# A change to a kernel

A Trainium2 kernel in raw Bass. Each change is traced through the code before it is run; then its result is given, and at the end why.

## The inputs

From the reference program:

~~~python
kernel_name = 'mk_decoder_preln_d4_seqx_r8_e7a077'
~~~

The reference program's inputs, by name, type and shape:

~~~text
x: float32 [8, 256, 128]
ctx_1024: float32 [8, 256, 128]
mask_Bx1xSxS2_ff0: float32 [8, 1, 256, 256]
L0_attn_w_attn: float32 [384, 128]
L0_attn_b_attn: float32 [384]
L0_attn_la_attn: float32 [32, 128]
L0_attn_lb_attn: float32 [384, 32]
L0_attn_w_proj: float32 [128, 128]
L0_attn_b_proj: float32 [128]
L0_attn_la_proj: float32 [32, 128]
L0_attn_lb_proj: float32 [128, 32]
L0_xattn_Wq: float32 [128, 128]
L0_xattn_bq: float32 [128]
L0_xattn_Wk: float32 [128, 128]
L0_xattn_bk: float32 [128]
L0_xattn_Wv: float32 [128, 128]
L0_xattn_bv: float32 [128]
L0_xattn_Wo: float32 [128, 128]
L0_xattn_bo: float32 [128]
L0_ffn_w_gate: int32 [384, 128]
L0_ffn_w_up: int32 [384, 128]
L0_ffn_w_down: int32 [128, 384]
L1_attn_Wq: float32 [128, 128]
L1_attn_Wk: float32 [128, 128]
L1_attn_Wv: float32 [128, 128]
L1_attn_Wo: float32 [128, 128]
L1_xattn_Wgq: float32 [64, 128]
L1_xattn_bgq: float32 [64]
L1_xattn_Wgk: float32 [64, 128]
L1_xattn_bgk: float32 [64]
L1_xattn_w_gate: float32 []
L1_xattn_b_gate: float32 []
L1_xattn_Wh: float32 [128, 128]
L1_xattn_bh: float32 [128]
L1_ffn_gate_w: float32 [8, 128]
L1_ffn_w1: float32 [8, 128, 512]
L1_ffn_w2: float32 [8, 512, 128]
L2_attn_Wq: float32 [128, 128]
L2_attn_Wk: float32 [128, 128]
L2_attn_Wv: float32 [128, 128]
L2_attn_Wo: float32 [128, 128]
L2_xattn_Wq: float32 [128, 128]
L2_xattn_Wk: float32 [128, 128]
L2_xattn_Wv: float32 [128, 128]
L2_ffn_gate_w: float32 [16, 128]
L2_ffn_w1: float32 [16, 128, 256]
L2_ffn_w2: float32 [16, 256, 128]
L3_xattn_wo_w: float32 [128, 128]
L3_xattn_wo_b: float32 [128]
L3_ffn_router_w: float32 [8, 128]
L3_ffn_expert_gate: float32 [8, 128, 256]
L3_ffn_expert_up: float32 [8, 128, 256]
L3_ffn_expert_down: float32 [8, 256, 128]
L3_ffn_shared_gate: float32 [128, 256]
L3_ffn_shared_up: float32 [128, 256]
L3_ffn_shared_down: float32 [256, 128]
~~~

## The kernel

This version passes the check below. Parts that the changes do not touch are left out, as marked.

~~~python
from contextlib import ExitStack
from dataclasses import dataclass
import numpy as np
import concourse.bass as bass
from concourse import mybir
F32 = mybir.dt.float32
BF16 = mybir.dt.bfloat16
I32 = mybir.dt.int32
ALU = mybir.AluOpType
ACT = mybir.ActivationFunctionType
AX = mybir.AxisListType
P = 128
B, S, D = 8, 256, 128
TPB = S // P
NT = B * TPB
H, HD = 16, 8
VW = HD + 1
BIG = -1.0e30
# ... lines 19 to 22 left out
        self.sem, self.n = sem, n
# ... lines 24 to 34 left out
    def step(self, ins):
        ins.then_inc(self.count.sem, 1)
        self.k += 1
        self.eng.wait_ge(self.count.sem, self.count.now(self.b, self.k))
# ... lines 39 to 54 left out
        def sb(name, shape, dt=F32):
            return ctx.enter_context(nc.sbuf_tensor(name, shape, dt))
# ... lines 57 to 65 left out
        self.ident = sb("ident", [P, P])
# ... lines 67 to 72 left out
def layernorm_scales(nc, mem, name, sem):
    with nc.Block() as block:
        @block.scalar
        def _(act):
            act.preload_act_table_set("natural_log_exp_and_others")
            nc.scalar.activation(mem.lnv[:], mem.mv[:, :, 1], ACT.Ln, bias=mem.eps[:]).then_inc(sem, 1)
            act.wait_ge(sem, 1)
            nc.scalar.activation(mem.rstd[:], mem.lnv[:], ACT.Exp, scale=-0.5).then_inc(sem, 1)
# ... lines 81 to 109 left out
def load_and_turn(nc, mem, w, dram):
    with ExitStack() as ctx:
        sems = ctx.enter_context(Semaphores(nc))
        def sb(name, shape, dt=F32):
            return ctx.enter_context(nc.sbuf_tensor(name, shape, dt))
        def sem(name):
            return sems(name)
# ... lines 117 to 133 left out
        loaded, first, casts = sem("weights_loaded"), sem("x_loaded"), sem("dequantized")
# ... lines 135 to 182 left out
        with nc.Block() as block:
            @block.sync
            def _(sp):
                for dst, src in firsts:
                    sp.dma_start(dst, src).then_inc(first, 16)
# ... lines 188 to 192 left out
            def _(pool):
                steps = Chain(pool, Count(built, 0))
                nc.gpsimd.iota(lane[:], pattern=[[0, P]], base=0, channel_multiplier=1).then_inc(lanes, 1)
                for dst in (mem.ident, mem.identb):
                    steps.step(nc.gpsimd.memset(dst[:], 0.0))
                    steps.step(nc.gpsimd.affine_select(out=dst[:], in_=dst[:], compare_op=ALU.not_equal, fill=1.0,
                                                       base=0, pattern=[[-1, P]], channel_multiplier=1))
                steps.step(nc.gpsimd.memset(w["causal"][:], 0.0))
                steps.step(nc.gpsimd.affine_select(out=w["causal"][:], in_=w["causal"][:], compare_op=ALU.is_ge,
                                                   fill=BIG, base=0, pattern=[[-1, P]], channel_multiplier=1))
                steps.step(nc.gpsimd.memset(w["strict"][:], 0.0))
                steps.step(nc.gpsimd.affine_select(out=w["strict"][:], in_=w["strict"][:], compare_op=ALU.is_gt,
                                                   fill=BIG, base=0, pattern=[[1, P]], channel_multiplier=-1))
# ... lines 206 to 213 left out
                steps.step(nc.gpsimd.affine_select(out=tri[half:P, 1, 3 * half:S], in_=tri[half:P, 1, 3 * half:S],
                                                   compare_op=ALU.is_ge, fill=BIG, base=0, pattern=[[-1, half]],
                                                   channel_multiplier=1))
                for dst in (w["sel"][:],):
                    steps.step(nc.gpsimd.memset(dst, 0.0))
                    for off in (0, 32):
                        steps.step(nc.gpsimd.affine_select(out=dst, in_=dst, compare_op=ALU.not_equal, fill=1.0,
                                                           base=-off, pattern=[[-1, H], [0, P]], channel_multiplier=1))
                steps.step(nc.gpsimd.memset(w["rows"][:], 1.0))
                steps.step(nc.gpsimd.affine_select(out=w["rows"][:], in_=w["rows"][:], compare_op=ALU.is_ge, fill=0.0, base=0,
                                                   pattern=[[-HD, H]], channel_multiplier=1))
                steps.step(nc.gpsimd.affine_select(out=w["rows"][:], in_=w["rows"][:], compare_op=ALU.is_ge, fill=0.0,
                                                   base=HD - 1, pattern=[[HD, H]], channel_multiplier=-1))
                steps.step(nc.gpsimd.memset(w["neg_ones"][:], -1.0))
                steps.step(nc.gpsimd.memset(w["neg_tri"][:], -1.0))
                steps.step(nc.gpsimd.affine_select(out=w["neg_tri"][:], in_=w["neg_tri"][:], compare_op=ALU.is_ge,
                                                   fill=0.0, base=0, pattern=[[-1, P]], channel_multiplier=1))
                steps.step(nc.gpsimd.memset(w["ones"][:], 1.0))
                steps.step(nc.gpsimd.memset(w["earlier"][:], 1.0))
                steps.step(nc.gpsimd.affine_select(out=w["earlier"][:], in_=w["earlier"][:], compare_op=ALU.is_gt,
                                                   fill=0.0, base=0, pattern=[[1, P]], channel_multiplier=-1))
                steps.step(nc.gpsimd.memset(mem.ones_row[:], 1.0))
                steps.step(nc.gpsimd.memset(mem.eps[:], EPS))
                steps.step(nc.gpsimd.iota(w["desc_int"][:], pattern=[[-1, 16]], base=16, channel_multiplier=0))
                steps.step(nc.gpsimd.memset(w["nm"][:], 0.0))
                steps.step(nc.gpsimd.memset(w["causal_f"][:], 0.0))
# ... lines 240 to 245 stand in the diff
                pe.wait_ge(built, 4)
                pe.wait_ge(loaded, 16 * len(loads))
                for i, (src, dst) in enumerate(turns):
# ... lines 249 to 254 left out
                    nc.tensor.transpose(psum[i % rings][0:src.shape[1], 0:r], src, mem.ident[0:r, 0:r]).then_inc(turned, 1)
# ... lines 256 to 260 left out
            def _(act):
                for i, (src, dst) in enumerate(turns):
                    if i % 2 == 0:
                        act.wait_ge(turned, i + 1)
                        nc.scalar.copy(dst, psum[i % rings][0:src.shape[1], 0:src.shape[0]]).then_inc(moved_act, 1)
            @block.vector
            def _(dve):
# ... lines 268 to 279 left out
                dve.wait_ge(first, 16)
# ... lines 281 to 284 left out
                for j in range(3):
                    nc.vector.tensor_scalar(ffn_nat[:, j, :], ffn_int[:, j, :], float(np.float32(1.0 / 127.0)), None,
                                            ALU.mult).then_inc(casts, 1)
# ... lines 288 to 325 left out
def multi_head(nc, mem, w, name, *, wq=None, wq_rot=None, wk=None, wk_rot=None, wv=None, wo, bq=None, bk=None, bv=None,
               bo=None, cross=False, lower=True, mask=None, dram_mask=None, scale=1.0, stick=False, relu=False):
    KEYS = (P, S) if lower else (S, S)
    FIRST = (0, P) if lower else (0, 0)
    AT = (0, S)
    WIDTH = S + S - FIRST[1]
    RING, LAG = 4, 3
    QUADS = H // 4
    rope = wq_rot is not None
    with ExitStack() as ctx:
        sems = ctx.enter_context(Semaphores(nc))
        def sb(n, shape, dt=F32):
            return ctx.enter_context(nc.sbuf_tensor(f"{name}_{n}", shape, dt))
# ... lines 339 to 350 left out
        probs = sb("probs", [P, RING, 2 * S])
        rec, y, yT = sb("rec", [P, TPB, H, 1]), sb("y", [P, TPB, D]), sb("yT", [P, S])
# ... lines 353 to 358 left out
        psT, psQ, psK, psO = ps("psT"), ps("psQ"), ps("psK"), ps("psO")
        bank = [ps(f"bank{i}") for i in range(RING)]
        O = psO[:, 0:TPB * H * VW].rearrange("p (t h e) -> p t h e", t=TPB, h=H)
# ... lines 362 to 369 left out
        s_proj, s_q, s_k, s_v = count("projected"), count("q_ready"), count("k_ready", H), count("v_ready")
        s_score, s_max = count("scores_done", H), count("max_done", H)
        s_mturned, s_nm = count("max_turned"), count("neg_max_ready")
        s_logit, s_prob, s_pv = count("logits_done", H), count("probs_ready", H), count("pv_done", H)
        s_y, s_yturned, s_yT, s_out, s_x = (count("y_ready"), count("y_turned"), count("yT_ready"),
# ... lines 375 to 377 left out
        s_z, s_min, s_act, s_ln = count("z_copied", H), count("z_clamped", QUADS), count("exp_done", QUADS), count("ln_done", QUADS)
# ... lines 379 to 381 left out
        with nc.Block() as block:
# ... lines 383 to 571 left out
            def _(act):
# ... lines 573 to 575 left out
                def keep_h(b):
                    act.wait_ge(s_hturned.sem, s_hturned.now(b, 1))
                    nc.scalar.copy(hT[:], pair[0]).then_inc(s_hT.sem, 1)
                def batch(b, final):
                    if wq is not None and not rope:
# ... lines 581 to 584 left out
                        nc.scalar.mul(qT[:], psQ[:, 0:S], scale if stick else 1.0).then_inc(s_q.sem, 1)
                    if stick:
                        for c in range(QUADS):
                            d = soft[:, 4 * c:4 * c + 4, :]
                            act.wait_ge(s_min.sem, s_min.now(b, c + 1))
                            nc.scalar.activation(d, d, ACT.Exp).then_inc(s_act.sem, 1)
                            act.wait_ge(s_act.sem, s_act.now(b, c + 1))
                            nc.scalar.activation(d, d, ACT.Ln, bias=1.0).then_inc(s_ln.sem, 1)
                    if dram_mask is not None:
                        act.wait_ge(s_mt.sem, s_mt.now(b, 1))
                        act.wait_ge(s_sum.sem, s_sum.before(b, H))
                        nc.scalar.copy(mcol[:], psQ[:]).then_inc(s_mcol.sem, 1)
                    for g in range(H):
# ... lines 598 to 600 left out
                        act.wait_ge(s_pv.sem, s_pv.now(b, g - RING + 1))
                        nc.scalar.activation(probs[:, g % RING, 0:WIDTH], src[:, 0:WIDTH], ACT.Exp,
                                             scale=1.0 if stick else scale
# ... lines 604 to 611 left out
                    act.wait_ge(s_out.sem, s_out.before(b, 1))
                    nc.scalar.copy(yT[:], turned_y).then_inc(s_yT.sem, 1)
# ... lines 614 to 616 left out
            def _(dve):
# ... lines 618 to 622 left out
                def keys_and_values(b, steps):
# ... lines 624 to 638 left out
                    dve.wait_ge(s_pv.sem, s_pv.before(b, H))
# ... lines 640 to 645 left out
                    nc.vector.tensor_copy(v[:, :, :, 0:HD], source).then_inc(s_v.sem, 1)
# ... lines 647 to 649 left out
                    for g in range(H):
                        nc.vector.tensor_scalar(kTm[:, g, :], keys, w["rows"][:, g:g + 1], None, ALU.mult).then_inc(s_k.sem, 1)
                def batch(b, final):
                    steps.batch(b)
                    if stick:
                        for c in range(QUADS + 1):
# ... lines 656 to 662 left out
                            if c > 0:
                                dve.wait_ge(s_ln.sem, s_ln.now(b, c))
# ... lines 665 to 697 left out
                    dve.wait_ge(s_pv.sem, s_pv.now(b, H))
                    side = y[:].rearrange("p t (h e) -> p t h e", h=H)
                    if stick:
# ... lines 701 to 703 left out
                        nc.vector.tensor_tensor(side, side, O[:, :, :, 0:HD], ALU.add).then_inc(s_y.sem, 1)
                    else:
                        steps.step(nc.vector.reciprocal(rec[:], O[:, :, :, HD:VW]))
                        dve.wait_ge(s_yturned.sem, s_yturned.before(b, 1))
                        nc.vector.tensor_tensor(side, O[:, :, :, 0:HD], rec[:].to_broadcast([P, TPB, H, HD]),
                                                ALU.mult).then_inc(s_y.sem, 1)
                    if not final and not rope:
                        keys_and_values(b + 1, steps)
                    dve.wait_ge(s_out.sem, s_out.now(b, 1))
# ... lines 713 to 716 left out
                    nc.vector.tensor_tensor(tile2(mem.x, b), tile2(mem.x, b), add, ALU.add).then_inc(s_x.sem, 1)
                    if not final and rope:
                        keys_and_values(b + 1, steps)
                    dve.wait_ge(s_x.sem, s_x.now(b, 1))
# ... lines 721 to 724 left out
                first = Chain(dve, Count(first_chain, 0))
                normalize(nc, mem, dve, first, 0, h).then_inc(s_h.sem, 1)
                keys_and_values(0, first)
# ... lines 728 to 731 left out
    cross: object
    far: object
    scores: tuple
# ... lines 735 to 741 stand in the diff
        sems = ctx.enter_context(Semaphores(nc))
        def sb(n, shape, dt=F32):
            return ctx.enter_context(nc.sbuf_tensor(f"{name}_{n}", shape, dt))
        def ps(n):
            return ctx.enter_context(nc.psum_tensor(f"{name}_{n}", [P, 512], F32))
        def sem(n):
            return sems(f"{name}_{n}")
        h = sb("h", [P, TPB, D])
        hT = sb("hT", [P, 2, S])
# ... lines 751 to 767 stand in the diff
        s_q, s_qT, s_k, s_kT = sem("q_projected"), sem("qT_ready"), sem("k_projected"), sem("kT_ready")
        s_qm, s_km = sem("q_masked"), sem("k_masked")
        s_vp, s_v = sem("v_projected"), sem("v_ready")
# ... lines 771 to 785 stand in the diff
                    for j in range(4):
                        last = nc.gpsimd.tensor_scalar(dst[:, b % 3, j, :], src[:, b % 3, :], w["rows4"][:, j:j + 1], None, ALU.mult)
                    last.then_inc(done, 1)
                def keep_x(b):
                    pool.wait_ge(s_bias_kept, 1)
                    pool.wait_ge(s_h, b + 1)
                    at = mem.x[:, b * TPB:(b + 1) * TPB, :]
                    nc.gpsimd.tensor_tensor(at, at, out_bias[:].unsqueeze(1).to_broadcast([P, TPB, D]), ALU.add).then_inc(s_biased, 1)
                for b in range(B):
                    if rope:
                        pool.wait_ge(s_rq, b + 1)
                        if b >= 3:
                            pool.wait_ge(s_fill, FILLS * (b - 2))
                        nc.gpsimd.tensor_tensor(qT[:, b % 3, :], turned[:, 0, :], turned[:, 1, :], ALU.add).then_inc(s_qT, 1)
                        pool.wait_ge(s_rk, b + 1)
                        if b >= 3:
                            pool.wait_ge(s_lf, FILLS * (b - 2))
                        nc.gpsimd.tensor_tensor(kT[:, b % 3, :], turned[:, 2, :], turned[:, 3, :], ALU.add).then_inc(s_kT, 1)
                    variants(kT, km, b, [(s_kT, b + 1)] + ([(s_fill, FILLS * (b - 2))] if b >= 3 else []), s_km)
                    variants(qT, qm, b, [(s_qT, b + 1)] + ([(s_lf, FILLS * (b - 2))] if b >= 3 else []), s_qm)
                    if biased:
# ... lines 807 to 817 stand in the diff
                        pe.wait_ge(s_rk if rope else s_kT, b)
                    for t in range(TPB):
                        last = nc.tensor.transpose(psM[:, t * P:(t + 1) * P], h[:, t, :], mem.ident[:])
# ... lines 821 to 823 left out
                def queries(b):
                    pe.wait_ge(s_hT, b + 1)
                    nc.tensor.matmul(psM[:, 0:S], wq, hT[:, b % 2, :], start=True, stop=True)
                    if rope:
                        nc.tensor.matmul(psM[:, S:2 * S], wq_rot, hT[:, b % 2, :], start=True, stop=True).then_inc(s_q, 1)
                    else:
                        nc.tensor.matmul(psM[:, S:2 * S], wk, source(b), start=True, stop=True).then_inc(s_q, 1)
                def keys(b):
                    pe.wait_ge(s_rq, b + 1)
# ... lines 833 to 839 stand in the diff
                    if b >= 2:
                        pe.wait_ge(s_nm, b - 1)
                        if b >= 3:
                            pe.wait_ge(s_x, b - 2)
                    pe.wait_ge(s_hT, b + 1)
                    src = source(b)
                    for t in range(TPB):
                        last = nc.tensor.matmul(psN[:, t * P:(t + 1) * P], src[:, t * P:(t + 1) * P], wv, start=True, stop=True)
                    last.then_inc(s_vp, 1)
                def fill(b, r, k):
                    i = FILLS * b + 3 * r + k
# ... lines 851 to 854 left out
                    rows = slice(32 * g, 32 * g + 32)
                    nc.tensor.matmul(psS[i % 2][:], qT[rows, b % 3, t * P:(t + 1) * P], km[rows, b % 3, :, u * P:(u + 1) * P],
                                     start=True, stop=True).then_inc(s_fill, 1)
                def logits(b, r, k):
# ... lines 859 to 861 left out
                    rows = slice(32 * r, 32 * r + 32)
# ... lines 863 to 868 left out
                def shift(b, r, k):
                    rows = slice(32 * r, 32 * r + 32)
# ... lines 871 to 874 left out
                    else:
                        for a in range(4):
                            nc.tensor.matmul(psL[k][:, a * P:(a + 1) * P], w["sel4"][rows, a, :], nm[rows, P:S],
                                             start=False, stop=False, skip_group_check=True)
                def hide(k):
                    if k < 2:
                        at = psL[k][:].rearrange("p (a q) -> p a q", a=2)
                        two = mem.identb[:].unsqueeze(1).to_broadcast([P, 2, P])
                        last = nc.tensor.matmul(at[:, :, 0:P], mask.near, two, start=False, stop=True, skip_group_check=True)
                        if mask.cross is not None:
                            last = nc.tensor.matmul(at[:, :, P:S], mask.cross, two, start=False, stop=True, skip_group_check=True)
                    else:
                        last = nc.tensor.matmul(psL[k][:], mask.far, mem.identb[:].unsqueeze(1).to_broadcast([P, 4, P]),
                                                start=False, stop=True, skip_group_check=True)
                    last.then_inc(s_lf, 1)
                def weigh(b, r):
# ... lines 891 to 904 stand in the diff
                    pe.wait_ge(s_v, min(b + 2, B))
                    if b >= 2:
                        pe.wait_ge(s_x, b - 1)
# ... lines 908 to 926 stand in the diff
                    if rope:
                        keys(b)
                    values(b)
                pe.wait_ge(s_km, 1)
                for r in range(4):
                    for k in range(3):
                        fill(0, r, k)
                turn_max(0)
                for b in range(B):
                    ahead = b + 1 < B
                    for r in range(4):
# ... lines 938 to 948 left out
                        if ahead:
                            fill(b + 1, r, 1)
                        logits(b, r, 2)
                        shift(b, r, 1)
                        if ahead:
                            fill(b + 1, r, 2)
# ... lines 955 to 959 left out
                        elif b > 0:
                            weigh(b - 1, 3)
                        if r == 0 and b + 2 < B:
# ... lines 963 to 969 stand in the diff
                            if b > 0:
                                project(b - 1)
                            if b + 2 < B and rope:
                                keys(b + 2)
                        if r == 3:
                            if b + 2 < B:
                                values(b + 2)
# ... lines 977 to 990 stand in the diff
                        act.wait_ge(s_vp, b - 1)
                    nc.scalar.copy(hT[:, b % 2, :], psM[:, 0:S]).then_inc(s_hT, 1)
                def keep_qk(b):
                    act.wait_ge(s_q, b + 1)
                    if b >= 3:
                        act.wait_ge(s_fill, FILLS * (b - 2))
                        act.wait_ge(s_lf, FILLS * (b - 2))
                        act.wait_ge(s_qm, b - 2)
                        act.wait_ge(s_km, b - 2)
                    for dst, at, bias, done in ((qT, psM[:, 0:S], bq, s_qT), (kT, psM[:, S:2 * S], bk, s_kT)):
                        if bias is None:
# ... lines 1002 to 1012 stand in the diff
                        keep_qk(b)
                for b in range(B):
                    for r in range(4):
                        for k in range(3):
                            i = FILLS * b + 3 * r + k
                            act.wait_ge(s_lf, i + 1)
# ... lines 1019 to 1037 stand in the diff
                    xb = mem.x[:, b * TPB:(b + 1) * TPB, :]
                    mean = mem.mv[:, b * TPB:(b + 1) * TPB, 0:1].to_broadcast([P, TPB, D])
                    rstd = mem.rstd[:, b * TPB:(b + 1) * TPB].unsqueeze(2).to_broadcast([P, TPB, D])
                    steps.step(nc.vector.tensor_tensor(h[:], xb, mean, ALU.subtract))
                    nc.vector.tensor_tensor(h[:], h[:], rstd, ALU.mult).then_inc(s_h, 1)
                def rotate(b):
                    dve.wait_ge(s_q, b + 1)
                    if b >= 1:
                        dve.wait_ge(s_qT, b)
                    nc.vector.tensor_tensor(turned[:, 0:2, :], psM[:].rearrange("p (a s) -> p a s", a=2), w["rope"][:],
                                            ALU.mult).then_inc(s_rq, 1)
                def rotate_keys(b):
                    dve.wait_ge(s_k, b + 1)
                    if b >= 1:
                        dve.wait_ge(s_kT, b)
                    nc.vector.tensor_tensor(turned[:, 2:4, :], psM[:].rearrange("p (a s) -> p a s", a=2), w["rope"][:],
                                            ALU.mult).then_inc(s_rk, 1)
                def keep_v(b):
# ... lines 1056 to 1063 stand in the diff
                    dve.wait_ge(s_fill, i + 1)
                    if k == 0:
                        if b >= 1 and r == 0:
# ... lines 1067 to 1070 left out
                    at = psS[i % 2][:].rearrange("p (j n) -> p j n", j=4)
                    if mask.scores[k] is None:
                        nc.vector.tensor_reduce(dst, at, AX.X, ALU.max).then_inc(s_red, 1)
# ... lines 1074 to 1076 left out
                    steps.step(nc.vector.tensor_tensor(masked[:].rearrange("p (j n) -> p j n", j=4), at,
                                                       mask.scores[k].unsqueeze(1).to_broadcast([P, 4, P]), ALU.add))
                    nc.vector.tensor_reduce(dst, masked[:].rearrange("p (j n) -> p j n", j=4), AX.X, ALU.max).then_inc(s_red, 1)
                def gather_max(b):
                    dve.wait_ge(s_red, FILLS * (b + 1))
                    steps.step(nc.vector.tensor_tensor(mx[:, 1, :, 0:4], part[:, 0, :, :], part[:, 1, :, :], ALU.max))
                    nc.vector.tensor_copy(mx[:, :, :, 4:8], mx[:, :, :, 0:4]).then_inc(s_mx, 1)
                def negate(b):
                    dve.wait_ge(s_mxt, b + 1)
                    steps.step(nc.vector.tensor_scalar(hi[:], psN[:, 0:S], -1.0, None, ALU.mult))
                    steps.step(nc.vector.tensor_scalar(hil[:], hi[:], w["low4"][:, 0:1], None, ALU.mult))
                    if b >= 1:
# ... lines 1089 to 1100 stand in the diff
                    dve.wait_ge(s_out, b + 1)
                    xb = mem.x[:, b * TPB:(b + 1) * TPB, :]
                    nc.vector.tensor_tensor(xb, xb, psN[:, 0:S].rearrange("p (t d) -> p t d", t=TPB), ALU.add).then_inc(s_x, 1)
                    dve.wait_ge(s_x, b + 1)
# ... lines 1105 to 1111 left out
                for b in range(2):
                    next_h(b + 1)
                    if rope:
                        rotate(b)
# ... lines 1116 to 1122 left out
                for b in range(B):
                    ahead = b + 1 < B
                    for r in range(4):
# ... lines 1126 to 1135 stand in the diff
                            if b + 2 < B and rope:
                                rotate_keys(b + 2)
                        if r == 3:
# ... lines 1139 to 1146 left out
                divide(B - 1)
                settle_x(B - 1)
def single_head(nc, mem, w, name, kind):
    gnosis, causal, dilated = kind == "gnosis", kind == "causal", kind == "dilated"
    KEYS = (P, S) if causal else (S, S)
    SC = float(D) ** -0.5
    with ExitStack() as ctx:
        sems = ctx.enter_context(Semaphores(nc))
        def sb(n, shape, dt=F32):
            return ctx.enter_context(nc.sbuf_tensor(f"{name}_{n}", shape, dt))
# ... lines 1157 to 1164 left out
        if gnosis:
            gT, sig, mixed = sb("gT", [GN, 2, S]), sb("tanh", [P, TPB, S]), sb("mixed", [P, TPB, S])
            y, yT = sb("y", [P, TPB, D]), sb("yT", [P, S])
        mx, neg, total, rec = sb("mx", [P, TPB, 1]), sb("neg", [P, TPB]), sb("total", [P, TPB]), sb("rec", [P, TPB])
        e, eT = sb("e", [P, TPB, S]), sb("eT", [P, TPB, S])
        psT, psQ, psV, psS, psG, psE, psO, psY = (ps(n) for n in ("psT", "psQ", "psV", "psS", "psG", "psE", "psO", "psY"))
# ... lines 1171 to 1175 left out
        s_eturned, s_eT, s_pv = count("e_turned"), count("eT_ready"), count("pv_done")
        s_y, s_yturned, s_yT, s_out, s_x = (count(n) for n in ("y_ready", "y_turned", "yT_ready", "out_done", "x_done"))
        chain = count("dve_chain", 8 + 2 * gnosis + dilated)
        layernorm_scales(nc, mem, name, scales)
        with nc.Block() as block:
# ... lines 1181 to 1190 left out
            def _(pe):
# ... lines 1192 to 1217 left out
                def batch(b, final):
# ... lines 1219 to 1225 left out
                    for t in range(TPB):
                        at = psS[:, t * S:t * S + KEYS[t]]
                        last = nc.tensor.matmul(at, qT[:, t * P:(t + 1) * P], kT[:, 0:KEYS[t]], start=True, stop=gnosis,
                                                skip_group_check=True)
# ... lines 1230 to 1258 left out
                    if gnosis:
                        pe.wait_ge(s_y.sem, s_y.before(b, 1))
                    else:
                        pe.wait_ge(s_x.sem, s_x.before(b, 1))
# ... lines 1263 to 1267 left out
                    last.then_inc(s_pv.sem, 1)
                    if not final and dilated:
                        turn(b + 1)
                    if gnosis:
                        pe.wait_ge(s_y.sem, s_y.now(b, 1))
                        pe.wait_ge(s_x.sem, s_x.before(b, 1))
# ... lines 1274 to 1277 left out
                        pe.wait_ge(s_yT.sem, s_yT.now(b, 1))
# ... lines 1279 to 1284 left out
                        last.then_inc(s_out.sem, 1)
# ... lines 1286 to 1295 left out
                def keep_h(b):
                    act.wait_ge(s_hturned.sem, s_hturned.now(b, 1))
                    act.wait_ge(s_score.sem, s_score.before(b, 1))
                    nc.scalar.copy(hT[:], psT[:, 0:S]).then_inc(s_hT.sem, 1)
# ... lines 1300 to 1398 left out
def normalize_and_turn(nc, mem, w, name, hT, h_all=None, router=None):
    with ExitStack() as ctx:
        sems = ctx.enter_context(Semaphores(nc))
        def sb(n, shape, dt=F32):
            return ctx.enter_context(nc.sbuf_tensor(f"{name}_{n}", shape, dt))
# ... lines 1404 to 1406 left out
        psT = ctx.enter_context(nc.psum_tensor(f"{name}_psT", [P, 512], F32))
# ... lines 1408 to 1475 left out
def turn_scaled(nc, mem, w, name, h_all, score, hsT):
    with ExitStack() as ctx:
# ... lines 1478 to 1481 left out
        psT = ctx.enter_context(nc.psum_tensor(f"{name}_psX", [P, 512], F32))
# ... lines 1483 to 1508 left out
def experts(nc, mem, w, name, members, func, gates=None, stats=True):
# ... lines 1510 to 1517 left out
        def sb(n, shape, dt=F32):
            return ctx.enter_context(nc.sbuf_tensor(f"{name}_{n}", shape, dt))
# ... lines 1520 to 1618 left out
def route_expert_choice(nc, mem, w, name, logits, gates, E, keep):
    with ExitStack() as ctx:
        sems = ctx.enter_context(Semaphores(nc))
        def sb(n, shape, dt=F32):
            return ctx.enter_context(nc.sbuf_tensor(f"{name}_{n}", shape, dt))
        def sem(n):
            return sems(f"{name}_{n}")
        R = B * E
        mx, total = sb("mx", [P, NT, 1]), sb("total", [P, NT, 1])
        ex, ready = sb("exp", [P, NT, E]), sb("probs", [P, TPB, B, E])
        rows, left = sb("rows", [R, S]), [sb(f"left{i}", [R, S]) for i in range(2)]
# ... lines 1630 to 1634 left out
        with nc.Block() as block:
            @block.vector
            def _(dve):
# ... lines 1638 to 1649 left out
                at = rows
                for i in range(keep // 8):
                    steps.step(nc.vector.max(best[:], at[:]))
                    steps.step(nc.vector.match_replace(left[i % 2][:], best[:], at[:], -1.0))
                    at = left[i % 2]
# ... lines 1655 to 1660 left out
            def _(act):
                act.wait_ge(chain, 2)
                nc.scalar.activation(ex[:], ex[:], ACT.Exp).then_inc(e_done, 1)
# ... lines 1664 to 1681 left out
def route_top2(nc, mem, w, name, logits, gates, E, capacity):
    with ExitStack() as ctx:
        sems = ctx.enter_context(Semaphores(nc))
        def sb(n, shape, dt=F32):
            return ctx.enter_context(nc.sbuf_tensor(f"{name}_{n}", shape, dt))
        def sem(n):
            return sems(f"{name}_{n}")
        wide = [P, NT, E]
        probs, rest, equal, count = sb("probs", wide), sb("rest", wide), sb("equal", wide), sb("count", wide)
# ... lines 1691 to 1696 left out
        with nc.Block() as block:
            @block.scalar
            def _(act):
                nc.scalar.activation(probs[:], logits[:], ACT.Exp, scale=-1.0).then_inc(e_done, 1)
# ... lines 1701 to 1703 left out
                nc.tensor.matmul(psR[:, 0, :, :], w["earlier"][:], count[:], start=True, stop=True)
# ... lines 1705 to 1729 left out
def route_top1(nc, mem, w, name, logits, gates, score, E):
    with ExitStack() as ctx:
        sems = ctx.enter_context(Semaphores(nc))
        def sb(n, shape, dt=F32):
            return ctx.enter_context(nc.sbuf_tensor(f"{name}_{n}", shape, dt))
        def sem(n):
            return sems(f"{name}_{n}")
        top, key, equal = sb("top", [P, NT, 1]), sb("key", [P, NT, 1]), sb("equal", [P, NT, E])
        chain, e_done = sem("chain"), sem("exp_done")
        with nc.Block() as block:
# ... lines 1740 to 1747 left out
            def _(act):
                act.wait_ge(chain, 1)
                nc.scalar.activation(score[:], top[:, :, 0], ACT.Exp, scale=-1.0).then_inc(e_done, 1)
def decoder(nc, dram, out):
    with ExitStack() as ctx:
        def sb(name, shape, dt=F32):
            return ctx.enter_context(nc.sbuf_tensor(name, shape, dt))
        mem = Mem(nc, ctx)
# ... lines 1756 to 1763 left out
        w["rope"] = sb("rope_cos_sin", [P, 2, S])
# ... lines 1765 to 1774 left out
        w["strict"] = sb("strict", [P, P], BF16)
        w["offset"] = sb("offset", [P, P], I32)
        w["sel"], w["nm"] = sb("sel", [P, H, P], BF16), sb("neg_max", [P, S], BF16)
# ... lines 1778 to 1783 stand in the diff
        w["late"] = ctx.enter_context(nc.semaphore("experts_loaded"))
        load_and_turn(nc, mem, w, dram)
        at, af, tb, tf = w["causal"][:], w["causal_f"][:], w["trinity"], w["trinity_f"]
        causal = Hidden(at, None, at, (af, None, af))
        trinity = Hidden(tb[:, 0, 0:P], tb[:, 1, 0:P], tb[:, 1, P:S], (tf[:, 0, 0:P], tf[:, 1, 0:P], tf[:, 1, P:S]))
        qk = float(HD) ** -0.5
        W0 = w["L0_attn_w_attn"]
        quad_heads(nc, mem, w, "L0a", wq=W0[:, 0:P], wk=W0[:, P:2 * P], wv=W0[:, 2 * P:3 * P], wo=w["L0_attn_w_proj"][:],
                   bq=0, bk=1, bv=2, bo=3, mask=causal, scale=qk)
        quad_heads(nc, mem, w, "L0x", wq=w["L0_xattn_Wq"][:], wk=w["L0_xattn_Wk"][:], wv=w["L0_xattn_Wv"][:],
                   wo=w["L0_xattn_Wo"][:], bq=3, bk=4, bv=5, bo=7, cross=True, mask=trinity, scale=qk)
# ... lines 1795 to 1797 left out
        multi_head(nc, mem, w, "L1a", wq=w["L1_attn_Wq"][:], wk=w["L1_attn_Wk"][:], wv=w["L1_attn_Wv"][:],
                   wo=w["L1_attn_Wo"][:], scale=qk, stick=True)
# ... lines 1800 to 1865 left out
~~~

## The check

Each version is built for the chip and then run in the instruction-level simulator with its race detector on. The run must end, and the outputs must be finite and agree with the reference within bounds. A version can fail by a data race, a semaphore race, a deadlock, NaN or inf, wrong values, a read of memory that it has not written, or a refusal by the build. The simulator fills memory that was never written with NaN and refuses most reads of bytes that still belong to an earlier tile.

## Change 1, to the kernel above

~~~diff
--- before.py
+++ after.py
@@ -240,6 +240,16 @@
                 steps.step(nc.gpsimd.affine_select(out=w["causal_f"][:], in_=w["causal_f"][:], compare_op=ALU.is_ge,
                                                    fill=BIG, base=0, pattern=[[-1, P]], channel_multiplier=1))
                 steps.step(nc.gpsimd.tensor_copy(w["trinity_f"][:], tri[:]))
+                steps.step(nc.gpsimd.memset(w["place"][:], 0.0))
+                for a in range(2):
+                    for r in range(2):
+                        at = w["place"][:, a, :].rearrange("p (j r e) -> p j r e", j=4, r=2)[:, :, r, 0:HD]
+                        steps.step(nc.gpsimd.affine_select(out=at, in_=at, compare_op=ALU.not_equal, fill=1.0, base=-64 * a - 32 * r,
+                                                           pattern=[[-HD, 4], [-1, HD]], channel_multiplier=1))
+                steps.step(nc.gpsimd.memset(w["spread"][:], 0.0))
+                at = w["spread"][:].rearrange("p (i e) -> p i e", e=16)
+                steps.step(nc.gpsimd.affine_select(out=at, in_=at, compare_op=ALU.not_equal, fill=1.0, base=-HD,
+                                                   pattern=[[-16, 8], [0, 16]], channel_multiplier=1))
                 w["built"] = steps.k
             @block.tensor
             def _(pe):
@@ -735,7 +745,7 @@
 def quad_heads(nc, mem, w, name, *, wq, wk, wv, wo, wq_rot=None, wk_rot=None, bq=None, bk=None, bv=None, bo=None,
                cross=False, mask, scale):
     KINDS = ((0, 0), (1, 0), (1, 1))
-    FILLS = 12
+    FILLS, SLOT = 12, 36
     rope = wq_rot is not None
     biased = bo is not None
     with ExitStack() as ctx:
@@ -751,17 +761,18 @@
         qT, kT = sb("qT", [P, 3, S]), sb("kT", [P, 3, S])
         qm, km = sb("qm", [P, 3, 4, S]), sb("km", [P, 3, 4, S])
         turned = sb("roped", [P, 4, S]) if rope else None
-        v = sb("v", [P, 3, TPB, H, VW])
+        v = sb("v", [P, 3, TPB * H * SLOT])
         mx, part = sb("mx", [P, TPB, 4, 32]), sb("mx_part", [P, 2, 4, 4])
         masked = sb("masked", [P, 512])
         hi, hil, nm = sb("max_hi", [P, S], BF16), sb("max_hi_low", [P, S], BF16), sb("neg_max", [P, S], BF16)
         probs = sb("probs", [P, 2, 3, 512])
-        rec, y, yT = sb("rec", [P, TPB, H, 1]), sb("y", [P, TPB, D]), sb("yT", [P, S])
+        raw, rec, yT = sb("raw", [P, 2, S]), sb("rec", [P, 2, S]), sb("yT", [P, 2, S])
+        wo_rows = sb("wo_rows", [P, 2, P])
         out_bias = sb("out_bias", [P, D]) if biased else None
         psS = [ps("psS0"), ps("psS1")]
         psL = [ps("psLA"), ps("psLB"), ps("psLC")]
         psO, psM, psN = ps("psO"), ps("psM"), ps("psN")
-        O = psO[:, 0:TPB * H * VW].rearrange("p (t h e) -> p t h e", t=TPB, h=H)
+        O = psO[:].rearrange("p (a q) -> p a q", a=2)
         scales, consts = sem("scales"), sem("consts")
         s_bias, s_bias_kept, s_biased = sem("bias_row"), sem("bias_kept"), sem("x_biased")
         s_h, s_turn, s_hT = sem("h_ready"), sem("h_turned"), sem("hT_ready")
@@ -771,15 +782,20 @@
         s_fill, s_red = sem("scores_filled"), sem("scores_reduced")
         s_mx, s_mxt, s_nm = sem("max_ready"), sem("max_turned"), sem("neg_max_ready")
         s_lf, s_prob, s_pv = sem("logits_filled"), sem("probs_ready"), sem("pv_done")
-        s_y, s_yt, s_yT, s_out, s_x = sem("y_ready"), sem("y_turned"), sem("yT_ready"), sem("out_done"), sem("x_done")
+        s_raw, s_den, s_ln, s_rec = sem("raw_ready"), sem("sums_spread"), sem("log_ready"), sem("reciprocal_ready")
+        s_yT, s_out, s_x = sem("yT_ready"), sem("out_done"), sem("x_done")
         s_rq, s_rk = sem("q_roped"), sem("k_roped")
         chain = sem("dve_chain")
         layernorm_scales(nc, mem, name, scales)
         with nc.Block() as block:
             @block.gpsimd
             def _(pool):
-                nc.gpsimd.memset(v[:], 1.0).then_inc(consts, 1)
+                nc.gpsimd.memset(v[:], 0.0).then_inc(consts, 1)
                 nc.gpsimd.memset(mx[:], 0.0).then_inc(consts, 1)
+                pool.wait_ge(consts, 2)
+                for i in range(3):
+                    at = v[:, i, :].rearrange("p (g e) -> p g e", e=SLOT)
+                    nc.gpsimd.memset(at[:, :, HD:VW], 1.0).then_inc(consts, 1)
                 def variants(src, dst, b, used, done):
                     for sm, value in used:
                         pool.wait_ge(sm, value)
@@ -807,11 +823,14 @@
                         keep_x(b)
             @block.tensor
             def _(pe):
+                def out_rows():
+                    for a in range(2):
+                        last = nc.tensor.matmul(psN[:, (a + 1) * P:(a + 2) * P], w["place"][:, a, :], wo, start=True, stop=True)
+                    last.then_inc(s_bias, 1)
                 def out_bias_row():
-                    pe.wait_ge(consts, 2)
                     nc.tensor.matmul(psN[:, 0:D], mem.ones_row[0:1, 0:P], mem.bias[0:1, bo, :], start=True, stop=False)
                     nc.tensor.matmul(psN[:, 0:D], w["bias_cols"][:, bv:bv + 1].to_broadcast([P, P]), wo, start=False,
-                                     stop=True).then_inc(s_bias, 1)
+                                     stop=True)
                 def turn(b):
                     pe.wait_ge(s_h, b + 1)
                     if b >= 1:
@@ -833,7 +852,7 @@
                     nc.tensor.matmul(psM[:, 0:S], wk, hT[:, b % 2, :], start=True, stop=True)
                     nc.tensor.matmul(psM[:, S:2 * S], wk_rot, hT[:, b % 2, :], start=True, stop=True).then_inc(s_k, 1)
                 def values(b):
-                    if b == 0 and biased:
+                    if b == 0:
                         pe.wait_ge(s_bias_kept, 1)
                     if b == 1:
                         pe.wait_ge(s_v, 1)
@@ -891,14 +910,21 @@
                     pe.wait_ge(s_prob, FILLS * b + 3 * r + 3)
                     pe.wait_ge(s_v, b + 1)
                     if r == 0 and b >= 1:
-                        pe.wait_ge(s_y, b)
-                    for j in range(4):
-                        g = 4 * r + j
-                        first = probs[:, r % 2, j // 2, (j % 2) * S:(j % 2) * S + S]
-                        low = probs[:, r % 2, 2, j * P:(j + 1) * P]
-                        nc.tensor.matmul(O[:, 0, g, :], first[:, 0:P], v[:, b % 3, 0, g, :], start=True, stop=True)
-                        nc.tensor.matmul(O[:, 1, g, :], first[:, P:S], v[:, b % 3, 0, g, :], start=True, stop=False)
-                        last = nc.tensor.matmul(O[:, 1, g, :], low, v[:, b % 3, 1, g, :], start=False, stop=True)
+                        pe.wait_ge(s_raw, b)
+                    a, odd = divmod(r, 2)
+                    for t in range(TPB):
+                        for j in range(4):
+                            g = 4 * r + j
+                            at = (t * H + g) * SLOT - 16 * odd
+                            rows = slice(32 * j, 32 * j + 32)
+                            if t == 0:
+                                nc.tensor.matmul(O[rows, a, :], v[:, b % 3, at:at + 32],
+                                                 probs[:, r % 2, j // 2, (j % 2) * S:(j % 2) * S + S],
+                                                 start=odd == 0, stop=False, skip_group_check=True)
+                            else:
+                                last = nc.tensor.matmul(O[rows, a, P:S], v[:, b % 3, at:at + 32],
+                                                        probs[:, r % 2, 2, j * P:(j + 1) * P],
+                                                        start=False, stop=odd == 1, skip_group_check=True)
                     last.then_inc(s_pv, 1)
                 def turn_max(b):
                     pe.wait_ge(s_mx, b + 1)
@@ -908,19 +934,20 @@
                     for t in range(TPB):
                         last = nc.tensor.transpose(psN[:, t * P:(t + 1) * P], mx[:, t, :, :].rearrange("p r c -> p (r c)"), mem.ident[:])
                     last.then_inc(s_mxt, 1)
-                def turn_y(b):
-                    pe.wait_ge(s_y, b + 1)
+                def spread_sums(b):
+                    pe.wait_ge(s_raw, b + 1)
                     pe.wait_ge(s_nm, min(b + 2, B))
-                    for t in range(TPB):
-                        last = nc.tensor.transpose(psN[:, t * P:(t + 1) * P], y[:, t, :], mem.ident[:])
-                    last.then_inc(s_yt, 1)
+                    nc.tensor.matmul(psN[:], w["spread"][:], raw[:], start=True, stop=True).then_inc(s_den, 1)
                 def project(b):
                     pe.wait_ge(s_yT, b + 1)
                     for t in range(TPB):
-                        last = nc.tensor.matmul(psN[:, t * P:(t + 1) * P], yT[:, t * P:(t + 1) * P], wo, start=True, stop=True)
+                        for a in range(2):
+                            last = nc.tensor.matmul(psN[:, t * P:(t + 1) * P], yT[:, a, t * P:(t + 1) * P], wo_rows[:, a, :],
+                                                    start=a == 0, stop=a == 1)
                     last.then_inc(s_out, 1)
                 if biased:
                     out_bias_row()
+                out_rows()
                 for b in range(2):
                     turn(b)
                     queries(b)
@@ -963,7 +990,7 @@
                             turn(b + 2)
                         if r == 1:
                             if b > 0:
-                                turn_y(b - 1)
+                                spread_sums(b - 1)
                             if b + 2 < B:
                                 queries(b + 2)
                         if r == 2:
@@ -977,14 +1004,15 @@
                             if ahead:
                                 turn_max(b + 1)
                 weigh(B - 1, 3)
-                turn_y(B - 1)
+                spread_sums(B - 1)
                 project(B - 1)
             @block.scalar
             def _(act):
                 act.preload_act_table_set("natural_log_exp_and_others")
+                act.wait_ge(s_bias, 1)
                 if biased:
-                    act.wait_ge(s_bias, 1)
-                    nc.scalar.copy(out_bias[:], psN[:, 0:D]).then_inc(s_bias_kept, 1)
+                    nc.scalar.copy(out_bias[:], psN[:, 0:D])
+                nc.scalar.copy(wo_rows[:], psN[:, P:3 * P].rearrange("p (a n) -> p a n", a=2)).then_inc(s_bias_kept, 1)
                 def keep_h(b):
                     act.wait_ge(s_turn, b + 1)
                     if b >= 2:
@@ -1002,11 +1030,18 @@
                             nc.scalar.copy(dst[:, b % 3, :], at).then_inc(done, 1)
                         else:
                             nc.scalar.activation(dst[:, b % 3, :], at, ACT.Identity, bias=w["bias_cols"][:, bias:bias + 1]).then_inc(done, 1)
-                def keep_y(b):
-                    act.wait_ge(s_yt, b + 1)
+                def keep_raw(b):
+                    act.wait_ge(s_pv, 4 * (b + 1))
                     if b >= 1:
-                        act.wait_ge(s_out, b)
-                    nc.scalar.copy(yT[:], psN[:, 0:S]).then_inc(s_yT, 1)
+                        act.wait_ge(s_yT, b)
+                    nc.scalar.copy(raw[:], O).then_inc(s_raw, 1)
+                def invert(b):
+                    act.wait_ge(s_den, b + 1)
+                    if b >= 1:
+                        act.wait_ge(s_yT, b)
+                    nc.scalar.activation(rec[:], psN[:].rearrange("p (a q) -> p a q", a=2), ACT.Ln).then_inc(s_ln, 1)
+                    act.wait_ge(s_ln, b + 1)
+                    nc.scalar.activation(rec[:], rec[:], ACT.Exp, scale=-1.0).then_inc(s_rec, 1)
                 for b in range(2):
                     keep_h(b)
                     if not rope:
@@ -1019,19 +1054,23 @@
                             if 4 * b + r >= 2:
                                 act.wait_ge(s_pv, 4 * b + r - 1)
                             nc.scalar.activation(probs[:, r % 2, k, :], psL[k][:], ACT.Exp, scale=scale).then_inc(s_prob, 1)
-                        if r == 0 and b + 2 < B:
-                            keep_h(b + 2)
+                        if r == 0:
+                            if b > 0:
+                                keep_raw(b - 1)
+                            if b + 2 < B:
+                                keep_h(b + 2)
                         if r == 1:
                             if b > 0:
-                                keep_y(b - 1)
+                                invert(b - 1)
                             if b + 2 < B and not rope:
                                 keep_qk(b + 2)
-                keep_y(B - 1)
+                keep_raw(B - 1)
+                invert(B - 1)
             @block.vector
             def _(dve):
                 steps = Chain(dve, Count(chain, 0))
                 dve.wait_ge(scales, 2)
-                dve.wait_ge(consts, 2)
+                dve.wait_ge(consts, 5)
                 def next_h(b):
                     if b >= 1:
                         dve.wait_ge(s_turn, b)
@@ -1056,8 +1095,8 @@
                     dve.wait_ge(s_vp, b + 1)
                     if b >= 3:
                         dve.wait_ge(s_pv, 4 * (b - 2))
-                    nc.vector.tensor_copy(v[:, b % 3, :, :, 0:HD], psN[:, 0:S].rearrange("p (t h e) -> p t h e", t=TPB, h=H)
-                                          ).then_inc(s_v, 1)
+                    nc.vector.tensor_copy(v[:, b % 3, :].rearrange("p (g e) -> p g e", e=SLOT)[:, :, 0:HD],
+                                          psN[:, 0:S].rearrange("p (g e) -> p g e", e=HD)).then_inc(s_v, 1)
                 def reduce(b, r, k):
                     i = FILLS * b + 3 * r + k
                     g = (r + 2) % 4
@@ -1089,12 +1128,10 @@
                         dve.wait_ge(s_lf, FILLS * b)
                     nc.vector.scalar_tensor_tensor(nm[:], psN[:, 0:S], -1.0, hil[:], ALU.mult, ALU.subtract).then_inc(s_nm, 1)
                 def divide(b):
-                    dve.wait_ge(s_pv, 4 * (b + 1))
-                    steps.step(nc.vector.reciprocal(rec[:], O[:, :, :, HD:VW]))
+                    dve.wait_ge(s_rec, b + 1)
                     if b >= 1:
-                        dve.wait_ge(s_yt, b)
-                    nc.vector.tensor_tensor(y[:].rearrange("p t (h e) -> p t h e", h=H), O[:, :, :, 0:HD],
-                                            rec[:].to_broadcast([P, TPB, H, HD]), ALU.mult).then_inc(s_y, 1)
+                        dve.wait_ge(s_out, b)
+                    nc.vector.tensor_tensor(yT[:], raw[:], rec[:], ALU.mult).then_inc(s_yT, 1)
                 def settle_x(b):
                     if biased:
                         dve.wait_ge(s_biased, b + 1)
@@ -1126,10 +1163,11 @@
                         for k in range(3):
                             if ahead:
                                 reduce(b + 1, r, k)
-                        if r == 0 and b > 0:
-                            divide(b - 1)
-                        if r == 1 and b + 2 < B and rope:
-                            rotate(b + 2)
+                        if r == 1:
+                            if b > 0:
+                                divide(b - 1)
+                            if b + 2 < B and rope:
+                                rotate(b + 2)
                         if r == 2:
                             if b > 0:
                                 settle_x(b - 1)
@@ -1778,6 +1816,7 @@
         w["rows"] = sb("head_rows", [P, H])
         w["rows4"], w["low4"], w["sel4"] = sb("quad_rows", [P, 4]), sb("low_rows", [P, 1]), sb("quad_sel", [P, 4, P], BF16)
         w["bias_cols"] = sb("bias_columns", [P, 6])
+        w["place"], w["spread"] = sb("place_rows", [P, 2, P]), sb("spread_sums", [P, P])
         w["causal_f"], w["trinity_f"] = sb("causal_f", [P, P]), sb("trinity_f", [P, TPB, S])
         w["neg_tri"], w["neg_ones"], w["ones"], w["earlier"] = (sb(n, [P, P]) for n in ("neg_tri", "neg_ones", "ones", "earlier"))
         w["desc"], w["desc_int"] = sb("desc", [P, 16]), sb("desc_int", [P, 16], I32)
~~~

### Trace

1. Hunks in order.
 - Pool builds `place` [P,2,P] and `spread` [P,P].
 - `SLOT`=36; `v` becomes [P,3,1152]; `raw`, `rec`, `yT` become [P,2,S]; `wo_rows` is added; `O` is now psO as [P,2,256].
 - `s_y`/`s_yt` are replaced by `s_raw`, `s_den`, `s_ln`, `s_rec`.
 - Pool zeroes `v` and sets ones; `consts` reaches 5.
 - PE gains `out_rows` (psN 128:384); the bias row loses its inc and its wait; `values(0)` always waits `s_bias_kept`.
 - `weigh` writes O transposed in quadrants. `turn_y` becomes `spread_sums` (all of psN). `project` sums two halves.
 - ACT gains `keep_raw` and `invert`. DVE's `keep_v` and `divide` change, and `divide` moves from r=0 to r=1.
 - The decoder allocates `place` and `spread`.

2. Does `place` hold the right permutation? Heads are g=4(2a+r)+j, so the source row is 8g+e = 64a+32r+8j+e. The select sets 1 where p-64a-32r-8j-e=0, at column 32j+16r+e. That matches. `spread` gets 1 at p=16i+8 for columns 16i..16i+15. Every select follows a memset through `steps.step`. The old block ends before use.

3. Do the windows into `v` hold only the intended head? For even r, g=0, t=0: at=0, slot positions 0..31, values at 0..7, one at 8, zeros after. For r=1, j=0, g=4: at=144-16=128, which covers positions 20..35 of slot 3 (zeros) and 0..15 of slot 4, so values land on output rows 16..23 and the sum on row 24. The last, t=1, g=15: 1116-16=1100 to 1132, inside 1152. `keep_v` writes 0:8 of each slot only, so the ones and zeros survive.

4. Who orders the fills of `v`? Pool waits `consts` 2 after both memsets, then adds three incs. DVE waits 5 before any `keep_v`, and PE reads `v` only after `s_v`. The wait on `consts` removed from PE is covered by that chain. The bias row itself reads `ones_row`, `bias`, `bias_cols` and `wo`, none of them guarded by `consts`.

5. Can `start` in psO destroy a partial sum? The Trainium skill's PSUM page says a first matmul clears bits of the whole bank over the quadrants written, not data. r=0 starts quadrant j once at t=0, the t=1 matmul and r=1 accumulate on columns 0:256. r=2 starts again for columns 256:512, when half 0 is complete and needs no more accumulation. r=3 accumulates. Each j has its own quadrant, with 32 output rows at partitions 0/32/64/96. All 128 rows are written, with zeros in spare rows. The shape is lhsT [128,32], rhs [128,256], out [32,256]: legal.

6. Values downstream: `spread_sums` gives each 16-row group its sum, so Ln has a positive input in every row, spare ones included. Exp(-ln) gives the reciprocal. The row e=8 becomes 1 and meets a zero row in `wo_rows`. Projection adds a=0 and a=1 in one group. Only ACT and DVE read PSUM. The maths closes.

7. `wo_rows` and bias: `s_bias` sits on the last of the PE matmuls, which complete in program order. ACT copies both pieces, incrementing `s_bias_kept` on the later one; its queue is FIFO. PE's `values(0)` waits that value, covering the later reads of `wo_rows` and the reuse of psN.

8. The SBUF buffers. `raw`: `keep_raw(b)` waits `s_yT` b, after `divide(b-1)`, which itself follows the PE read through `s_den` and `s_rec`. `rec`: same wait; Exp waits `s_ln`. `yT`: `divide(b)` waits `s_out` b. psO: `weigh(b,0)` waits `s_raw` b. All closed.

9. Is there a cycle? At trip b, PE weighs (b-1,3) at r=0, ACT copies raw after the r=0 exps, PE spreads at r=1, ACT inverts after the r=1 exps, DVE divides after reducing (b+1,1), PE projects at r=2. Each step needs only an earlier one in these orders. No cycle is visible.

10. psN, middle trip b=3. `turn_max(3)` is read by `negate(3)` (`s_nm` 4); `spread_sums(2)` waits `s_raw` 3 and `s_nm` 4. Ln reads; `project(2)` waits `s_yT` 3, after that read. `settle_x(2)` reads and raises `s_x` to 3; `values(5)` waits `s_x` 3, then `turn_max(4)` waits `s_v` 6 and `s_x` 3. So the next spread is behind `settle_x(2)`. Trip b=6: no `values(8)`, but `turn_max(7)` waits `s_x` 6, after `settle_x(5)`. Closed.

11. psN, last trip b=7. At r=2 `project(6)` writes psN 0:256 (`s_out` 7), and DVE's `settle_x(6)` reads psN and raises `s_x` to 7. At r=3 `b + 2 < B` and `ahead` are both false, so neither `values` nor `turn_max` runs. PE then issues `weigh(7,3)` and `spread_sums(7)`, which overwrites the whole bank. What orders that write after the DVE read?
 - `s_nm` min(9,8)=8 comes from `negate(7)`, before `settle_x(6)`.
 - `s_raw` 8 comes from ACT `keep_raw(7)`, which waits `s_pv` 32 and `s_yT` 7. `s_yT` 7 is `divide(6)`, issued by DVE at r=1, before `settle_x(6)` at r=2.
 - `weigh(7,3)` waits `s_prob` 96 and `s_v` 8, neither later than `settle_x(6)`.

12. Did the old code have the link? `turn_y(7)` waited `s_y` 8, raised by `divide(7)`, issued by DVE after `settle_x(6)`. The change moves this signal to ACT and drops that DVE order. The printed `settle_x` waits for `s_out` and, when biased, Pool's `s_biased`, so it may lag. Left-out waits in `logits` and `shift` are unseen, but no printed one mentions `s_x` there.

13. Space grows by 10368 bytes for `v`, 3968 for raw/rec/yT against y/rec/yT, 1024 for `wo_rows` and 1536 for the two constants; the total cannot be formed.

14. Weighing: mapping, accumulation and buffers close. The open access is the last `spread_sums(7)` writing psN against `settle_x(6)` reading it. Neither side is ordered, so a race detector is expected to report it at the end of the first quad layer, ahead of any value error. Space is the lesser risk.

Verdict before the run: it fails with a data race (chance of passing: 17 in 100).

### Result

The version failed with a data race.

~~~text
PsumBankConflict: PSUM bank conflict (core 0): PE WRITE(L0a_psN) and the earlier DVE READ(L0a_psN) both use PSUM bank 7, partitions 0-31, and nothing orders them: the earlier instruction is DVE instruction #346 and engine PE is only synchronized with DVE instructions through #345.
Prior Instruction I-3015 : DVE TensorTensor wait:S[L0a_out_done]>=7 out=[dt.float32@x_resid_set+1536:[[2048, 128], [1, 256]]] in=[dt.float32@x_resid_set+1536:[[2048, 128], [1, 256]], dt.float32@L0a_psN_set:[[512, 128], [1, 256]]] op=AluOpType.add  update:S[L0a_x_done]++1
Current Instruction I-1978 :  PE Matmult wait:S[L0a_neg_max_ready]>=8 out=[dt.float32@L0a_psN_set:[[512, 128], [1, 512]]] in=[dt.float32@L0a_raw_set:[[512, 128], [1, 512]], dt.float32@spread_sums_set:[[128, 128], [1, 128]]] start_tensor_calc=True stop_tensor_calc=True tile_size=(128, 128) tile_position=(0, 0)  update:S[L0a_sums_spread]++1
~~~

## Trying a fix

Step 11 found this fault. I-1978 is the matmul of `spread_sums(7)`, whose `neg_max_ready` wait is 8; I-3015 is the add of `settle_x(6)`, waiting `out_done` 7. It is DVE #346, while PE is synchronized only through #345. `spread_sums` needs `s_x` at b.

~~~diff
--- before.py
+++ after.py
@@ -937,4 +937,6 @@
                 def spread_sums(b):
                     pe.wait_ge(s_raw, b + 1)
+                    if b >= 1:
+                        pe.wait_ge(s_x, b)
                     pe.wait_ge(s_nm, min(b + 2, B))
                     nc.tensor.matmul(psN[:], w["spread"][:], raw[:], start=True, stop=True).then_inc(s_den, 1)
~~~

For b=7 the wait asks for 7, which the add of `settle_x(6)` itself raises after `project(6)`, already issued by PE, so no cycle arises. Earlier trips ask for sums already settled a trip before. The increment to b+1 follows `project(b)`, later on PE than the wait, so it cannot race. No memory is added. The remaining risks are later layers, the space total and values that the early stop hid. Chance of passing: 85 in 100.

The patched version passed the check.

The run confirms the added wait in the simulator; the patched version was not run on a chip. The patch cures the fault. For b from 1 to 6 it adds no order, since `turn_max(b + 1)` already waited `s_x` b; only `spread_sums(7)` gains one. It gives up only the freedom to write psN before `settle_x(6)` has read it, and every part of the change stays. No other printed place needs the mend.

## Why change 1 failed

The rule, from the message, is that accesses by two engines to one PSUM bank on the same partitions must be ordered. Before the change that order came with `s_y` 8: DVE raised it in `divide(7)`, after `settle_x(6)` in its own queue, so `turn_y(7)` was covered. A chip is exposed too: the Trainium skill's PSUM page describes a collision error with wrong reads, and a write landing early would spoil the addition. Whether the timing meets there is not run.

The trace in hindsight. The forecast was right. Step 11 decided it, and step 12 named the lost order. Step 13 recounts correctly: with `VW` = 9 the old `v` is 3 × 2 × 16 × 9 × 4 = 3456 bytes per partition, the new one 3 × 1152 × 4 = 13824, so growth is 10368. The other growth figures recount correctly too. Step 12 left open the unseen waits in `logits` and `shift`; the message settles that none helps. The patched version keeps the layout, so the open space doubt is settled for the build; the mapping and accumulation in steps 2 to 6 are also borne out in the simulator.

To carry over. When the evacuation of a result moves from one engine to another, list what the old signal also ordered, above all reads of a shared PSUM bank, and trace the last trip, where the conditional stages that carried other waits no longer run.
